# A change to a kernel

A Trainium2 kernel in Tile. Each change is traced through the code before it is run; then its result is given, and at the end why.

## The inputs

From the reference program:

~~~python
kernel_name = 'mk_perceiver_d2_seqx_r2_9e5c8c'
~~~

The reference program's inputs, by name, type and shape:

~~~text
x: float32 [8, 64, 512]
ctx_1024: float32 [8, 1601, 512]
mask_BxS2_bf1: bool [8, 1601]
L0_xattn_Wq: float32 [1024, 512]
L0_xattn_Wkv: float32 [2048, 512]
L0_xattn_Wout: float32 [512, 1024]
L0_xattn_b_out: float32 [512]
L0_attn_q_w: float32 [1024, 512]
L0_attn_k_w: float32 [256, 512]
L0_attn_v_w: float32 [256, 512]
L0_attn_o_w: float32 [512, 1024]
L0_attn_dw_r: float32 [512, 1, 7]
L0_attn_pw_r: float32 [512, 512]
L0_attn_dw_i: float32 [512, 1, 7]
L0_attn_pw_i: float32 [512, 512]
L0_attn_gate_w: float32 [512, 512]
L0_attn_alpha_raw: float32 [1]
L0_ffn_W_proj: float32 [512, 512]
L0_ffn_b_proj: float32 [512]
L0_ffn_W_gate: float32 [512, 8]
L0_ffn_W1: float32 [8, 512, 2048]
L0_ffn_b1: float32 [8, 2048]
L0_ffn_ln1_g: float32 [8, 2048]
L0_ffn_ln1_b: float32 [8, 2048]
L0_ffn_W2: float32 [8, 2048, 512]
L0_ffn_b2: float32 [8, 512]
L0_ffn_ln_g: float32 [512]
L0_ffn_ln_b: float32 [512]
L1_xattn_Wq: float32 [512, 512]
L1_xattn_bq: float32 [512]
L1_xattn_Wk: float32 [512, 512]
L1_xattn_bk: float32 [512]
L1_xattn_Wv: float32 [512, 512]
L1_xattn_bv: float32 [512]
L1_xattn_Wp: float32 [512, 512]
L1_xattn_bp: float32 [512]
L1_xattn_q_gamma: float32 [32]
L1_xattn_q_beta: float32 [32]
L1_xattn_k_gamma: float32 [32]
L1_xattn_k_beta: float32 [32]
L1_attn_Wq: float32 [512, 512]
L1_attn_Wk: float32 [512, 512]
L1_attn_Wv: float32 [512, 512]
L1_attn_u: float32 [16, 32]
L1_attn_v: float32 [16, 32]
L1_attn_Wo: float32 [512, 512]
L1_attn_bo: float32 [512]
L1_ffn_w1: float32 [2048, 512]
L1_ffn_b1: float32 [2048]
L1_ffn_w2: float32 [512, 2048]
L1_ffn_b2: float32 [512]
~~~

## The kernel

This version passes the check below. Parts that the changes do not touch are left out, as marked.

~~~python
from contextlib import ExitStack
import numpy as np
import concourse.bass as bass
import concourse.tile as tile
from concourse import mybir
from concourse.bass import ds, ts
from concourse.masks import make_identity
F32 = mybir.dt.float32
BF16 = mybir.dt.bfloat16
U8 = mybir.dt.uint8
AF = mybir.ActivationFunctionType
ALU = mybir.AluOpType
AX = mybir.AxisListType
PSUM = bass.MemoryType.PSUM
DRAM = bass.MemoryType.DRAM
P = 128
B, S, D = 8, 64, 512
# ... lines 18 to 20 left out
KT = [(k, min(P, NKV - k)) for k in range(0, NKV, P)]
KC = [(k, min(512, NKV - k)) for k in range(0, NKV, 512)]
NG = 8
FMAX = float(np.finfo(np.float32).max)
EPS = 1e-5
MAGIC = 1.5 * 2.0**23
class Ctx:
    def __init__(self, tc, pool):
        self.tc = tc
        self.nc = nc = tc.nc
        self.turn = 0
        self.ident = pool.tile([P, P], F32, tag="ident", name="ident")
        make_identity(nc, self.ident)
        self.nhalf = pool.tile([P, 16], F32, tag="nhalf", name="nhalf")
        nc.gpsimd.memset(self.nhalf, -0.5)
# ... lines 36 to 41 left out
    def rsqrt(self, out, in_, scale, eps, tmp):
        self.nc.vector.tensor_scalar(tmp, in_, scale, eps, ALU.mult, ALU.add)
        self.nc.gpsimd.tensor_tensor(out, tmp, self.nhalf[:, : out.shape[-1]], ALU.pow)
    def layernorm(self, pool, x, out):
# ... lines 46 to 54 left out
        for t in range(NT):
            nc.vector.tensor_scalar(
                out[:, t, :], x[:, t, :], mv[:, t, 0:1], rstd[:, t : t + 1], ALU.subtract, ALU.mult
# ... lines 58 to 65 left out
def bcast_rows(ap, n=P):
    return ap.unsqueeze(0).partition_broadcast(n) if ap.ndim == 1 else ap.partition_broadcast(n)
MASKED = -(2.0**126)
H2 = P // 2
NK = len(KT)
TAIL, LAST = KT[-1][1], NK - 1
HALF = NG // 2 * P
QH = HALF // 2
NPAIR = LAST // 2
# ... lines 75 to 82 left out
def l0_xattn(K, x, d, ternary):
    tc, nc = K.tc, K.nc
    with ExitStack() as es:
        wp = es.enter_context(tc.tile_pool(name="a_w", bufs=1))
        cp = es.enter_context(tc.tile_pool(name="a_ctx", bufs=NPAIR))
        dp = es.enter_context(tc.tile_pool(name="a_d", bufs=1, space=DRAM))
        ps_x = es.enter_context(tc.tile_pool(name="a_ps_x", bufs=2, space=PSUM))
        ps_y = es.enter_context(tc.tile_pool(name="a_ps_y", bufs=2, space=PSUM))
        ps_z = es.enter_context(tc.tile_pool(name="a_ps_z", bufs=2, space=PSUM))
# ... lines 92 to 94 left out
        ones = wp.tile([P, H2], F32, tag="ones", name="ones")
        nc.gpsimd.memset(ones, 1.0)
        ctxT_tail = wp.tile([P, DC, P], F32, tag="ctxT_tail", name="ctxT_tail")
        nc.gpsimd.memset(ctxT_tail, 0.0)
        ctx_tail = wp.tile([P, D], F32, tag="ctx_tail", name="ctx_tail")
        bias = wp.tile([P, B, NK], F32, tag="bias", name="bias")
        qk_all = dp.tile([B, P, DC, NG, 2, S], F32, tag="qk_all", name="qk_all")
# ... lines 102 to 106 left out
        def load_columns(b):
            pairs = []
            for i in range(NPAIR):
                q = cp.tile([P, 7, QH], F32, tag="pair", name="ctxT")
                for j in range(2):
                    nc.sync.dma_start(
                        q[:, ds(2 * j, 2), :].rearrange("p h (c n) -> p (h c) n", n=P),
                        d["ctxT"][b, :, ts(2 * i + j, P)].rearrange("(c p) n -> p c n", p=P),
                    )
                Quarters.left(nc, q)
                pairs.append(q)
            return pairs
        def load_rows(b):
            pairs = []
            for i in range(NPAIR):
                q = cp.tile([P, 7, QH], F32, tag="pair", name="ctx")
                for j in range(2):
                    nc.sync.dma_start(
                        q[:, 0:4, :].rearrange("p (h j) n -> p j h n", j=2)[:, j],
                        d["ctx"][b, ts(2 * i + j, P), :].rearrange("p (h n) -> p h n", n=QH),
                    )
                Quarters.left(nc, q)
                pairs.append(q)
            return pairs
        def load_tails(b):
            nc.sync.dma_start(
                ctxT_tail[:, :, :TAIL], d["ctxT"][b, :, LAST * P :].rearrange("(c p) n -> p c n", p=P)
            )
            nc.sync.dma_start(ctx_tail[:TAIL], d["ctx"][b, LAST * P :, :])
        def right_of(qk):
            t = wp.tile([P, 4, 2, QH], F32, tag="qt", name="qt")
            b11, b12 = qk[:, 0:2, :QH], qk[:, 0:2, QH:]
            b21, b22 = qk[:, 2:4, :QH], qk[:, 2:4, QH:]
            nc.gpsimd.tensor_sub(t[:, 0], b12, b11)
            nc.gpsimd.tensor_sub(t[:, 1], b22, t[:, 0])
            nc.gpsimd.tensor_sub(t[:, 2], b22, b12)
            nc.gpsimd.tensor_sub(t[:, 3], b21, t[:, 1])
            return t
        def queries_of(b, half):
            qk = wp.tile([P, DC, HALF], F32, tag="qk", name="qk")
            nc.sync.dma_start(
                qk.rearrange("p c n -> p c n"),
                qk_all[b, :, :, ts(half, NG // 2)].rearrange("p c g h q -> p c (g h q)"),
            )
            return qk, right_of(qk)
        with tc.tile_pool(name="a_q", bufs=1) as qp, tc.tile_pool(name="a_st", bufs=3) as stp:
            wqT = qp.tile([P, DC, 1024], F32, tag="wqT", name="wqT")
            wk = qp.tile([P, NG, D], F32, tag="wk", name="wk")
            xn = qp.tile([P, NT, D], F32, tag="xn", name="xn")
            xnT = qp.tile([P, DC, B * S], F32, tag="xnT", name="xnT")
            qT = qp.tile([P, NG, B * S], F32, tag="qT", name="qT")
# ... lines 158 to 161 left out
            m8 = qp.tile([B * NK, P], U8, tag="m8", name="m8")
            m32 = qp.tile([B * NK, P], F32, tag="m32", name="m32")
            nc.gpsimd.memset(m8, 0)
            for b in range(B):
                nc.scalar.dma_start(
                    m8[b * NK : b * NK + LAST, :], d["mask"][b, : LAST * P].rearrange("(k p) -> k p", p=P)
                )
                nc.scalar.dma_start(m8[b * NK + LAST : (b + 1) * NK, :TAIL], d["mask"][b : b + 1, LAST * P :])
            load_tails(0)
            ctxT = load_columns(0)
# ... lines 172 to 175 left out
            for g in range(NG):
                ps = bank([P, B * S], "q_ps")
                for c in range(DC):
                    nc.tensor.matmul(ps, lhsT=wqT[:, c, ts(g, P)], rhs=xnT[:, c, :], start=c == 0, stop=c == DC - 1)
                nc.scalar.mul(qT[:, g, :], ps, 64**-0.5)
            qk = wp.tile([P, DC, HALF], F32, tag="qk", name="qk")
            for g in range(0, NG, 2):
                for c in range(DC):
                    stage = stp.tile([P, B, 2, 2, S], F32, tag="stage", name="stage")
                    for i in range(2):
                        pair = [bank([P, B, S], "qk_ps") for _ in range(2)]
                        for h in range(2):
                            nc.tensor.matmul(
                                pair[h].rearrange("p b q -> p (b q)"),
                                lhsT=wk[ds(h * H2, H2), g + i, ts(c, P)],
                                rhs=qT[ds(h * H2, H2), g + i, :],
# ... lines 192 to 194 left out
                        for h in range(2):
                            K.copy(stage[:, :, i, h, :], pair[h])
                    if g < NG // 2:
                        nc.gpsimd.tensor_copy(
                            qk[:, c, ds(g * P, 2 * P)], stage[:, 0].rearrange("p g h q -> p (g h q)")
                        )
                    b0 = 1 if g < NG // 2 else 0
                    nc.sync.dma_start(
                        qk_all[b0:, :, c, g : g + 2].rearrange("b p g h q -> p b (g h q)"),
                        stage[:, b0:].rearrange("p b g h q -> p b (g h q)"),
                    )
            now = qk, right_of(qk)
            nc.vector.tensor_copy(m32, m8)
            ps = ps_m.tile([P, B * NK], F32, tag="mm", name="m_ps")
            nc.tensor.transpose(ps, m32, K.ident[: B * NK, : B * NK])
            nc.vector.tensor_scalar(
                bias.rearrange("p b k -> p (b k)"), ps, 1.0, -MASKED, ALU.subtract, ALU.mult
            )
            for t in range(NT):
                nc.vector.tensor_add(x[:, t, :], x[:, t, :], bo)
# ... lines 215 to 229 stand in the diff
            def add(self, mul, take):
                x_, y_, z_ = (
                    pool.tile([P, HALF], F32, tag=tag, name=f"{tag}_ps")[:, :QH]
                    for pool, tag in ((ps_x, "x"), (ps_y, "y"), (ps_z, "z"))
                )
                p1 = tp.tile([P, QH], F32, tag="p1", name="p1")
                u2 = tp.tile([P, QH], F32, tag="u2", name="u2")
                p5 = tp.tile([P, QH], F32, tag="p5", name="p5")
                mul(x_, 1, True)
                take.p1(p1, x_)
                self.seventh()
                mul(z_, 5, True)
                take.p5(p5, z_)
                mul(y_, 2, True)
                take.c11(y_, p1)
                self.fourth()
                mul(x_, 6, False)
                take.u2(u2, x_)
                mul(z_, 3, False)
                take.c12(z_, u2)
                self.before = mul, take, x_, p5
            def seventh(self):
                if self.before:
                    mul, take, x_, p5 = self.before
                    mul(x_, 7, False)
                    take.c22(x_, p5)
            def fourth(self):
                if self.before:
                    mul, take, x_, _ = self.before
                    mul(x_, 4, False)
                    take.c21(x_)
                self.before = None
            def end(self):
# ... lines 263 to 270 stand in the diff
            p1 = u2 = p5 = keep
            def sum(self, j, n, ps, other):
                nc.vector.scalar_tensor_tensor(
                    self.s[:, self.k + j, ts(n, QH)], ps, self.bias[j], other, ALU.add, ALU.add
                )
            def c11(self, ps, p1):
                self.sum(0, 0, ps, p1)
            def c12(self, ps, u2):
                self.sum(0, 1, ps, u2)
            def c22(self, ps, p5):
# ... lines 281 to 289 stand in the diff
            }
            ps = ps_m.tile([P, HALF], F32, tag="mm", name="s_ps")
            for c in range(DC):
                nc.tensor.matmul(ps, lhsT=ctxT_tail[:, c, :], rhs=qk[:, c, :], start=c == 0, stop=c == DC - 1)
            nc.scalar.activation(s[:, LAST, :], ps, AF.Identity, bias=bias[:, b, LAST : LAST + 1], scale=1.0)
            run = Run()
            for i in range(NPAIR):
                def mul(ps, n, start, i=i):
                    for e in range(2):
                        nc.tensor.matmul(
                            ps,
                            lhsT=ctxT[i][:, Quarters.LEFT[n], ts(e, P)],
                            rhs=right[n][:, e, :],
                            start=start and e == 0,
# ... lines 304 to 324 stand in the diff
            top = tp.tile([P, 4], F32, tag="top", name="top")
            nc.vector.tensor_reduce(top, ps, AX.X, ALU.max)
            ps = ps_m.tile([P, HALF], F32, tag="mm", name="top_ps")
            for i in range(4):
# ... lines 329 to 343 stand in the diff
            def of(self, h, n):
                return self.a[:, 2 * h + self.m, ts(n, QH)]
            def keep(self, out, ps, h, n):
                if self.first:
                    nc.scalar.copy(out, ps)
                else:
                    nc.vector.tensor_add(out, ps, self.of(h, n))
# ... lines 351 to 354 left out
            def p5(self, out, ps):
                if self.first:
                    w = ps_m.tile([P, HALF], F32, tag="mm", name="w_ps")[:, :QH]
# ... lines 358 to 362 left out
            def c11(self, ps, p1):
                if self.first:
                    self.tail(ps, 0, 0, False)
                nc.vector.tensor_add(self.of(0, 0), ps, p1)
            def c12(self, ps, u2):
                if self.first:
                    self.tail(ps, 0, 1, False)
                nc.vector.tensor_add(self.of(0, 1), ps, u2)
            def c22(self, ps, p5):
                nc.vector.tensor_add(self.of(1, 1), ps, p5)
            def c21(self, ps):
                if self.first:
                    self.tail(ps, 1, 0, False)
# ... lines 376 to 395 stand in the diff
                            nc.tensor.matmul(
                                ps,
                                lhsT=ctx[pair][:, Quarters.LEFT[n], ts(m, P)],
                                rhs=right[n][:, i, :],
                                start=start and i == 0,
                                stop=i == 2,
                                skip_group_check=not start,
                            )
                    def tail(ps, h, n, start, m=m):
                        nc.tensor.matmul(
                            ps,
                            lhsT=ctx_tail[:TAIL, ts(2 * h + m, P)],
                            rhs=s[:TAIL, LAST, ts(n, QH)],
                            start=start,
                            stop=True,
                            skip_group_check=not start,
                        )
                    run.add(mul, Mixed(a, m, part == 0, tail))
# ... lines 414 to 426 stand in the diff
            for g in range(NG // 2):
                for c in range(DC):
                    for h in range(2):
                        nc.tensor.matmul(
                            ps[ds(h * H2, H2), g, :],
                            lhsT=wvT[:, c, ds((half * (NG // 2) + g) * P + h * H2, H2)],
                            rhs=a5[:, c, g, h, :],
                            start=c == 0,
                            stop=c == DC - 1,
                        )
# ... lines 437 to 475 stand in the diff
PADL = NHIGH + KS - 1
def fourier_constants():
    n = np.arange(S)
    f = np.arange(S // 2 + 1)
    ang = 2 * np.pi * ((f[:, None] * n[None, :]) % S) / S
    fwd = np.stack([np.cos(ang), -np.sin(ang)])
# ... lines 482 to 488 left out
    for b in range(2):
        at = slice(b * NHIGH, (b + 1) * NHIGH)
        for part in range(2):
            conv[b, :, part, b, KS - 1 :] = fwd[part, NLOW:].T
            high[b, :, part, at] = fwd[part, NLOW:].T
            ihigh[part, at, b, :] = inv[part, NLOW:]
            mean[b, :, part, at] = 1.0 / S
    low = np.zeros((B, S, B, 2, NLOW))
    ilow = np.zeros((B, 2, NLOW, B, S))
    for b in range(B):
        for part in range(2):
            low[b, :, b, part] = fwd[part, :NLOW].T
            ilow[b, part, :, b] = inv[part, :NLOW]
    group = np.arange(64) // NLOW
    apart = np.where(group[:, None] == group[None, :], 0.0, -FMAX)
    f32 = {
# ... lines 505 to 509 left out
        "c_ilow": ilow.reshape(64, B * S),
# ... lines 511 to 513 left out
def l0_attn(K, x, d, after_loads):
    tc, nc = K.tc, K.nc
    with ExitStack() as es:
        wp = es.enter_context(tc.tile_pool(name="b_w", bufs=1))
# ... lines 518 to 540 left out
        nc.sync.dma_start(raw, d["L0a_alpha"].unsqueeze(0).partition_broadcast(64))
# ... lines 542 to 545 left out
        ps = pm.tile([P, D], F32, tag="mm", name="xl_ps")
# ... lines 547 to 550 left out
        ps = pm.tile([P, DC, 64], F32, tag="mm", name="xlT_ps")
# ... lines 552 to 557 left out
        qb = bp.tile([P, NG, P], F32, tag="qb", name="qb")
        nc.gpsimd.memset(qb, 0.0)
        ps = pm.tile([P, NG, 64], F32, tag="mm", name="q_ps")
        for g in range(NG):
# ... lines 562 to 565 left out
        for h in range(2):
            r = ds(64 * h, 64)
            nc.scalar.mul(qb[r, :, ds(64 * h, 64)], ps[r], 64**-0.5)
        kT = bp.tile([P, 4, 64], F32, tag="kT", name="kT")
        ps = pm.tile([P, 4, 64], F32, tag="mm", name="k_ps")
# ... lines 571 to 577 left out
        ps = pm.tile([P, 256], F32, tag="mm", name="v_ps")
# ... lines 579 to 595 left out
        s = bp.tile([P, NG, 64], F32, tag="s", name="s")
        ps = pm.tile([P, NG, 64], F32, tag="mm", name="s_ps")
        for g in range(NG):
            nc.tensor.matmul(ps[:, g, :], lhsT=qb[:, g, :], rhs=kT[:, g // 2, :], start=True, stop=True)
        nc.vector.tensor_add(s, ps, apart.unsqueeze(1).to_broadcast([P, NG, 64]))
        rs = softmax_rows(K, rp, s)
        p = pairs_attend(
            K, bp, pm, s, rs, [v[:, ds(64 * (g // 2), 64)] for g in range(NG)], 64, shared=True
        )
        pT = bp.tile([P, 4, P], F32, tag="pT", name="pT")
        ps = pm.tile([P, 4, P], F32, tag="mm", name="pT_ps")
# ... lines 607 to 610 left out
        nc.vector.tensor_scalar(alpha[:, 1:2], alpha[:, 0:1], -1.0, 1.0, ALU.mult, ALU.add)
        fused = bp.tile([64, D], F32, tag="fused", name="fused")
        nc.vector.tensor_scalar_mul(fused, xl, alpha[:, 1:2])
        ps = pm.tile([P, D], F32, tag="mm", name="a_ps")
        for n in range(8):
            nc.tensor.matmul(
                ps[:64],
                lhsT=pT[:, n // 2, ds(64 * (n % 2), 64)],
# ... lines 619 to 622 left out
        nc.vector.scalar_tensor_tensor(fused, ps[:64], alpha[:, 0:1], fused, ALU.mult, ALU.add)
        z = bp.tile([P, DC, NT, 2, 64], F32, tag="z", name="z")
        nc.gpsimd.memset(z, 0.0)
        for c in range(DC):
            for part in range(2):
                y = rp.tile([P, B, NHIGH], F32, tag="y", name="y")
                src = xc[:, c, part].rearrange("p t b l -> p (t b) l")
                for j in range(KS):
                    w = dw[:, c, part, j : j + 1]
                    if j == 0:
                        nc.vector.tensor_scalar_mul(y, src[:, :, ds(j, NHIGH)], w)
                    else:
                        nc.vector.scalar_tensor_tensor(y, src[:, :, ds(j, NHIGH)], w, y, ALU.mult, ALU.add)
                nc.scalar.activation(
                    z[:, c, :, part, : 2 * NHIGH], y.rearrange("p (t b) l -> p t (b l)", b=2), AF.Gelu
# ... lines 638 to 683 left out
        ps = psum.tile([P, 4, P], F32, tag="mm", name="pa_t")
# ... lines 685 to 688 left out
    ps = psum.tile([P, NG, 64], F32, tag="mm", name="pa_ps")
# ... lines 690 to 693 left out
def own_heads(K, o, ps, rs, e, shared=False):
# ... lines 695 to 713 left out
class Experts:
    MORE = 2
    def __init__(self, K, pool, d):
        self.K, self.pool, self.d = K, pool, d
        self.more = None
        self.held = {}
# ... lines 720 to 735 left out
        self.held[e] = w1, w2
def l0_ffn(K, x, d, experts):
    tc, nc = K.tc, K.nc
    with ExitStack() as es:
        wp = es.enter_context(tc.tile_pool(name="c_w", bufs=1))
        bp = es.enter_context(tc.tile_pool(name="c_b", bufs=1))
        lp = es.enter_context(tc.tile_pool(name="c_l", bufs=2))
        experts.more = es.enter_context(tc.tile_pool(name="c_m", bufs=experts.MORE))
        ph = es.enter_context(tc.tile_pool(name="c_psh", bufs=4, space=PSUM))
        pt = es.enter_context(tc.tile_pool(name="c_pst", bufs=2, space=PSUM))
# ... lines 746 to 752 left out
        before = weight("c_before", [P, P], d["c_before"])
        slot = weight("c_slot", [P, P], d["c_slot"])
# ... lines 755 to 760 left out
        ones = wp.tile([P, P], F32, tag="ones", name="ones")
# ... lines 762 to 765 left out
        with tc.tile_pool(name="c_q", bufs=1) as qp:
# ... lines 767 to 787 left out
            top = qp.tile([P, NT], F32, tag="top", name="top")
# ... lines 789 to 836 left out
        class Hidden:
            def __init__(self, e, got):
                self.e, (self.tok, self.b1, self.b2) = e, got
                self.w1, self.w2 = experts.held.pop(e)
                self.h = rp.tile([P, HID], F32, tag="h", name="h")
                self.st = rp.tile([P, 4, 6], F32, tag="st", name="st")
                self.hT = rp.tile([P, 16, CAP], F32, tag="hT", name="hT")
# ... lines 844 to 859 left out
            def turn(self, n):
                ps = pt.tile([P, 4, CAP], F32, tag="t", name="hT_ps")
                for i in range(4):
                    f = 4 * n + i
                    nc.tensor.transpose(ps[:, i, :], self.h[:, ts(f, P)], K.ident)
                    nc.scalar.activation(
                        self.hT[:, f, :], ps[:, i, :], AF.Gelu,
                        bias=be1[:, self.e, f : f + 1], scale=g1[:, self.e, f : f + 1],
# ... lines 868 to 876 left out
        now, after = Hidden(0, gather(0)), gather(1)
# ... lines 878 to 880 left out
        for e in range(E_):
# ... lines 882 to 894 left out
            now = then
# ... lines 896 to 931 left out
def l1_xattn(K, x, d):
    tc, nc = K.tc, K.nc
    NK = len(KT)
    with ExitStack() as es:
        wp = es.enter_context(tc.tile_pool(name="d_w", bufs=1))
        cp = es.enter_context(tc.tile_pool(name="d_c", bufs=5))
        rp = es.enter_context(tc.tile_pool(name="d_r", bufs=3))
        ps_s = es.enter_context(tc.tile_pool(name="d_ps_s", bufs=3, space=PSUM))
# ... lines 940 to 950 left out
            t = cp.tile([P, DC, CK[-1][1]], F32, tag="ctxT", name="ctxT")
# ... lines 952 to 956 left out
        ctxT = [load(0, i) for i in range(4)]
# ... lines 958 to 962 left out
        wo = chunked(wp, "L1x_Wp")
# ... lines 964 to 967 left out
        ones = wp.tile([P, 64], F32, tag="ones", name="ones")
# ... lines 969 to 983 left out
        ps = ps_t.tile([P, DC], F32, tag="t", name="bk_ps")
        nc.tensor.matmul(ps, lhsT=center, rhs=bk, start=True, stop=True)
        nc.vector.tensor_copy(bk, ps)
        def project_keys(ctxT, c, r):
            sums = None
            for i, (k0, n) in enumerate(CK):
# ... lines 990 to 997 left out
                if i % 2 == 0:
                    sums = [sq]
# ... lines 1000 to 1011 left out
                rows = last_sums if g else rp.tile([P, 384], F32, tag="sums", name="sums", bufs=2)
# ... lines 1013 to 1035 left out
        ps = ps_m.tile([P, D], F32, tag="mm", name="bo_ps")
# ... lines 1037 to 1041 left out
        with tc.tile_pool(name="d_q", bufs=1) as qp, tc.tile_pool(name="d_l", bufs=2) as lp:
# ... lines 1043 to 1072 left out
        tp = es.enter_context(tc.tile_pool(name="d_t", bufs=2))
# ... lines 1074 to 1083 left out
        def scores(b, c, r):
            s = sp.tile([P, 2, NK, P], F32, tag="s", name="s")
            for k0 in range(0, NK, 4):
                n = min(4, NK - k0)
                pair = [ps_s.tile([P, 4, P], F32, tag="s", name="s_ps") for _ in range(2)]
                for i in range(n):
                    for j in range(2):
                        rows = ds(64 * j, 64)
                        nc.tensor.matmul(
                            pair[j][:, i, :],
                            lhsT=kT[c][rows, ts(k0 + i, P)],
                            rhs=qb[rows, c, b].rearrange("p h q -> p (h q)"),
                            start=True,
                            stop=True,
                        )
                for j in range(2):
                    out = s[:, j, ds(k0, n), :].rearrange("p k (h q) -> p k h q", h=2)
                    in_ = pair[j][:, :n, :].rearrange("p k (h q) -> p k h q", h=2)
                    by = r[:, ds(k0, n), ds(2 * j, 2)].unsqueeze(3).to_broadcast([P, n, 2, S])
                    if k0 + n < NK:
                        nc.vector.tensor_mul(out, in_, by)
                    else:
                        nc.vector.scalar_tensor_tensor(out, in_, past[:, 0:1], by, ALU.add, ALU.mult)
            return s
        def fold(s, op, out):
            t = tp.tile([P, 2, 6, P], F32, tag="fold", name="fold", bufs=1)
            nc.vector.tensor_tensor(t, s[:, :, 0:6, :], s[:, :, 6:12, :], op)
            nc.vector.tensor_tensor(t[:, :, 0:3, :], t[:, :, 0:3, :], t[:, :, 3:6, :], op)
            nc.vector.tensor_tensor(out, t[:, :, 0, :], t[:, :, 1, :], op)
            nc.vector.tensor_tensor(t[:, :, 3, :], t[:, :, 2, :], s[:, :, 12, :], op)
            nc.vector.tensor_tensor(out, out, t[:, :, 3, :], op)
        def softmax(s):
            m = tp.tile([P, 2, P], F32, tag="m", name="m")
            fold(s, ALU.max, m)
            ps = ps_t.tile([P, 2, P], F32, tag="t", name="m_ps")
            for j in range(2):
                nc.tensor.transpose(ps[:, j, :], m[:, j, :], K.ident)
            top = tp.tile([P, 2], F32, tag="top", name="top")
            nc.vector.tensor_reduce(top, ps, AX.X, ALU.max)
            ps = ps_t.tile([P, 2, P], F32, tag="t", name="top_ps")
            for j in range(2):
                nc.tensor.matmul(
                    ps[:, j, :], lhsT=top[:, j : j + 1].to_broadcast([P, P]), rhs=K.ident, start=True, stop=True
                )
            for j in range(2):
                nc.vector.tensor_sub(s[:, j], s[:, j], ps[:, j, :].unsqueeze(1).to_broadcast([P, NK, P]))
                nc.scalar.activation(s[:, j], s[:, j], AF.Exp)
            total = tp.tile([P, 2, P], F32, tag="total", name="total")
            fold(s, ALU.add, total)
            return total
        def attend(c, s, total, acc, rs):
            for k in range(NK):
                for j in range(2):
                    nc.tensor.matmul(
                        acc[ds(64 * j, 64), c, :],
                        lhsT=v[:, k, ds(c * P + 64 * j, 64)],
                        rhs=s[:, j, k, :],
                        start=k == 0,
                        stop=k == NK - 1,
                    )
            ps = ps_t.tile([P, P], F32, tag="t", name="sum_ps")
            for j in range(2):
                nc.tensor.matmul(ps[ds(64 * j, 64)], lhsT=ones, rhs=total[:, j, :], start=True, stop=True)
            nc.vector.reciprocal(rs[:, c, :], ps)
        def project_out(t, oT):
            ps = ps_m.tile([P, D], F32, tag="mm", name="out_ps")
            for c in range(DC):
                nc.tensor.matmul(
                    ps,
                    lhsT=oT[:, c].rearrange("p b q -> p (b q)"),
                    rhs=wo[:, c, :],
                    start=c == 0,
                    stop=c == DC - 1,
                )
            nc.vector.tensor_add(x[:, t, :], x[:, t, :], ps)
        oT = None
        for b in range(B):
            more = b + 1 < B
# ... lines 1162 to 1165 left out
            s, total = [None] * DC, [None] * DC
# ... lines 1167 to 1200 left out
            if b % 2 == 0:
                oT = tp.tile([P, DC, 2, S], F32, tag="oT", name="oT", bufs=1)
            for i in range(4):
                r, own = ds(DH * i, DH), ds(64 * (i % 2), 64)
                nc.vector.tensor_mul(oT[r, :, b % 2, :], acc[r, :, own], rs[r, :, own])
            ctxT, r_of = after, r_next
        project_out(NT - 1, oT)
# ... lines 1208 to 1213 left out
def l1_attn(K, x, d, while_shifting):
    tc, nc = K.tc, K.nc
    with ExitStack() as es:
        wp = es.enter_context(tc.tile_pool(name="e_w", bufs=1))
# ... lines 1218 to 1220 left out
        qp = tc.tile_pool(name="e_q", bufs=1)
# ... lines 1222 to 1231 left out
        wk, wv, wo = chunked("L1a_Wk"), chunked("L1a_Wv"), chunked("L1a_Wo")
        bo = weight("L1a_bo", [P, D], bcast_rows(d["L1a_bo"]))
        shift = dp.tile([B, 2, DC, 2, S * (S + 1)], F32, tag="shift", name="shift")
        xT = wp.tile([P, DC, B * S], F32, tag="xT", name="xT")
        qu = wp.tile([P, DC, B, 2, S], F32, tag="qu", name="qu")
        qv = q_pool.tile([P, DC, B, 2, S], F32, tag="qv", name="qv")
# ... lines 1238 to 1244 left out
        for c in range(DC):
            ps = pm.tile([P, B * S], F32, tag="mm", name="q_ps")
            for i in range(DC):
                nc.tensor.matmul(ps, lhsT=wq[:, i, ts(c, P)], rhs=xT[:, i, :], start=i == 0, stop=i == DC - 1)
            for i in range(4):
                r = ds(DH * i, DH)
                q = ps[r].rearrange("p (b q) -> p b q", b=B)
                nc.scalar.activation(
                    qv[r, c, :, i % 2, :], q, AF.Identity, bias=uvs[r, 1, c : c + 1], scale=DH**-0.5
                )
                nc.vector.tensor_scalar(
                    qu[r, c, :, i % 2, :], q, uv[r, 0, c : c + 1], DH**-0.5, ALU.add, ALU.mult
                )
        def of_pairs(t, qb, rhs, name):
            halves = [pm.tile([P, DC, 2, S], F32, tag="mm", name=name) for _ in range(2)]
            for c in range(DC):
                for b in range(2):
                    for j in range(2):
                        r = ds(64 * j, 64)
# ... lines 1264 to 1271 left out
        for t in range(NT):
# ... lines 1273 to 1277 left out
            for b in range(2):
                for h in range(2):
                    nc.sync.dma_start(
                        shift[2 * t + b, :, :, h, :].rearrange("j c (q k) -> q (j c) k", k=S + 1),
                        y[ds(64 * h, 64), :, :, b, :].rearrange("q j c k -> q (j c) k"),
# ... lines 1283 to 1286 left out
        kT = bp.tile([P, DC, B * S], F32, tag="kT", name="kT")
        v = bp.tile([P, NT, D], F32, tag="v", name="v")
        shifted = []
        for t in range(NT):
            z = bp.tile([P, 2, 2, DC, S], F32, tag=f"z{t}", name=f"z{t}")
            for b in range(2):
                for h in range(2):
                    nc.sync.dma_start(
                        z[ds(64 * h, 64), b].rearrange("q j c k -> q (j c) k"),
                        shift[2 * t + b, :, :, h, S:].rearrange("j c (q k) -> q (j c) k", k=S),
                    )
            shifted.append(z)
        for c in range(DC):
            ps = pm.tile([P, B * S], F32, tag="mm", name="k_ps")
# ... lines 1301 to 1308 left out
        def probabilities(t):
            z = shifted[t].rearrange("p b j c k -> p j c b k")
            p = rp.tile([P, 2, DC, 2, S], F32, tag="p", name="p")
            halves = of_pairs(t, qu, lambda r, c, b: kT[r, c, ds(b * S, S)], "s_ps")
# ... lines 1313 to 1316 left out
            wide = m.unsqueeze(2).to_broadcast([P, 16, S])
            nc.vector.tensor_reduce(m, rows, AX.X, ALU.max)
            nc.vector.tensor_sub(rows, rows, wide)
            nc.scalar.activation(rows, rows, AF.Exp)
            nc.vector.tensor_reduce(m, rows, AX.X, ALU.add)
# ... lines 1322 to 1332 left out
        def attend(t, pT):
            o = [pm.tile([P, DC, 2, S], F32, tag="mm", name="o_ps") for _ in range(2)]
            for c in range(DC):
                for j in range(2):
                    for b in range(2):
                        r = ds(64 * b, 64)
                        nc.tensor.matmul(
                            o[b][ds(64 * j, 64), c].rearrange("p h q -> p (h q)"),
                            lhsT=v[r, t, ds(c * P + 64 * j, 64)],
                            rhs=pT[r, j, c, :],
                            start=True,
                            stop=True,
                        )
            oT = rp.tile([P, DC, 2, S], F32, tag="oT", name="oT")
            for b in range(2):
                for i in range(4):
                    r = ds(DH * i, DH)
                    (nc.vector.tensor_copy if i % 2 else nc.scalar.copy)(oT[r, :, b, :], o[b][r, :, i % 2, :])
            return oT
        def out(t, oT):
            ps = pm.tile([P, D], F32, tag="mm", name="out_ps")
            for c in range(DC):
                nc.tensor.matmul(
                    ps,
                    lhsT=oT[:, c].rearrange("p b q -> p (b q)"),
                    rhs=wo[:, c, :],
# ... lines 1359 to 1364 left out
        for t in range(NT):
            if t + 1 < NT:
                p[t + 1] = probabilities(t + 1)
            out(t, attend(t, turn(p[t])))
class TernaryWeights:
    PIECES = 16
    def __init__(self, K, pool, memory, d):
# ... lines 1372 to 1377 stand in the diff
        self.w1_out = memory.tile([P, DC, HID], BF16, tag="w1_out", name="w1_out")
        self.w2_out = memory.tile([P, HID // P, D], BF16, tag="w2_out", name="w2_out")
        self.from_ = [d["L1f_w1T"][ts(i // 2, P), ts(i % 2, 1024)] for i in range(8)]
        self.from_ += [d["L1f_w2T"][ts(i, 256), :].rearrange("(c p) n -> p c n", p=P) for i in range(8)]
        self.to = [self.w1_out[:, i // 2, ts(i % 2, 1024)] for i in range(8)]
        self.to += [self.w2_out[:, ts(i, 2), :] for i in range(8)]
    def pass_by(self, pool, i):
        w = pool.tile([P, 1024], F32, tag="wraw", name="wraw")
# ... lines 1386 to 1389 left out
    def measure(self, pool, i):
        w = self.pass_by(pool, i)
        self.nc.scalar.activation(w, w, AF.Abs, accum_out=self.part[:, i // 8, i % 8 : i % 8 + 1])
    def scales(self, ps, ones):
        nc = self.nc
        nc.tensor.matmul(
            ps, lhsT=ones.to_broadcast([P, P]), rhs=self.part.rearrange("p n c -> p (n c)"), start=True, stop=True
        )
        nc.vector.tensor_reduce(self.size, ps.rearrange("p (n c) -> p n c", c=8), AX.X, ALU.add)
        nc.vector.tensor_scalar(self.size, self.size, 1.0 / (HID * D), 1e-5, ALU.mult, ALU.max)
        nc.vector.reciprocal(self.scale, self.size)
    def round(self, pool, i):
# ... lines 1402 to 1410 stand in the diff
        self.w1 = pool.tile([P, DC, HID], BF16, tag="w1q", name="w1q")
        self.w2 = pool.tile([P, HID // P, D], BF16, tag="w2q", name="w2q")
        for c in range(4):
            nc.sync.dma_start(self.w1[:, c, :], self.w1_out[:, c, :])
        for c in range(4):
            nc.sync.dma_start(self.w2[:, ts(c, 4), :], self.w2_out[:, ts(c, 4), :])
def rms_levels(K, pool, y, scratch, out):
# ... lines 1418 to 1422 left out
    scale = pool.tile([P, 1], F32, tag="rl_scale", name="rl_scale")
# ... lines 1424 to 1427 left out
    nc.vector.tensor_scalar(am, am, rms, 1e-5, ALU.mult, ALU.max)
    nc.vector.reciprocal(scale, am)
    nc.vector.tensor_scalar_mul(scale, scale, 127.0)
    nc.vector.tensor_scalar_mul(level, am, 1.0 / 127.0)
    nc.vector.tensor_scalar(y, y, rms, scale, ALU.mult, ALU.mult)
    nc.vector.tensor_scalar(out, y, MAGIC, MAGIC, ALU.add, ALU.subtract)
    return level
def l1_ffn(K, x, d, w):
    tc, nc = K.tc, K.nc
    with ExitStack() as es:
        wp = es.enter_context(tc.tile_pool(name="f_w", bufs=1))
        rp = es.enter_context(tc.tile_pool(name="f_r", bufs=2))
        ph = es.enter_context(tc.tile_pool(name="f_psh", bufs=4, space=PSUM))
        pt = es.enter_context(tc.tile_pool(name="f_pst", bufs=2, space=PSUM))
# ... lines 1442 to 1448 left out
        def first(t):
# ... lines 1450 to 1454 left out
            ps = pt.tile([P, 4, P], BF16, tag="t", name="xT_ps")
# ... lines 1456 to 1459 left out
            for n in range(4):
# ... lines 1461 to 1465 left out
                nc.vector.scalar_tensor_tensor(
                    h[:, ts(n, 512)], ps, level, b1[:, ts(n, 512)], ALU.mult, ALU.add
# ... lines 1468 to 1473 left out
        def second(t, hq, level):
            hT = rp.tile([P, 16, P], BF16, tag="hT", name="hT")
            for n in range(4):
                ps = pt.tile([P, 4, P], BF16, tag="t", name="hT_ps")
# ... lines 1478 to 1484 left out
            nc.vector.scalar_tensor_tensor(o, ps, level, b2, ALU.mult, ALU.add)
            nc.vector.tensor_add(o, o, x[:, t, :])
            nc.sync.dma_start(d["out"][ts(t, P), :], o)
        before = None
        for t in range(NT):
            got = first(t)
            if before is not None:
                second(t - 1, *before)
            before = got
        second(NT - 1, *before)
def program(tc, d):
    nc = tc.nc
    with tc.tile_pool(name="const", bufs=1) as cp, tc.tile_pool(name="memory", bufs=1, space=DRAM) as memory:
        K = Ctx(tc, cp)
        x = cp.tile([P, NT, D], F32, tag="x", name="x")
        nc.sync.dma_start(x, d["x"].rearrange("(t p) d -> p t d", p=P))
        w = TernaryWeights(K, cp, memory, d)
        l0_xattn(K, x, d, w)
        with tc.tile_pool(name="experts", bufs=4) as ep:
# ... lines 1504 to 1507 left out
        with tc.tile_pool(name="ternary", bufs=1) as tp:
            l1_attn(K, x, d, lambda: w.load(tp))
            l1_ffn(K, x, d, w)
def pair_rows(w, groups, e):
    n = NG // groups
    return w.reshape(groups, n, 2, e, D).transpose(0, 2, 1, 3, 4).reshape(groups, 2, n * e, D)
def layout(i):
# ... lines 1515 to 1520 left out
    return {
        "x": i["x"].reshape(B * S, D),
        "ctx": i["ctx_1024"],
        "ctxT": i["ctx_1024"].transpose(0, 2, 1),
# ... lines 1525 to 1528 left out
        "L0x_Wo": i["L0_xattn_Wout"].T,
# ... lines 1530 to 1558 left out
        "c_center": (np.eye(P) - np.kron(np.eye(P // DH), np.ones((DH, DH))) / DH).astype(np.float32),
# ... lines 1560 to 1592 left out
~~~

## The check

Each version is built for the chip and then run in the instruction-level simulator with its race detector on. The run must end, and the outputs must be finite and agree with the reference within bounds. A version can fail by a data race, a semaphore race, a deadlock, NaN or inf, wrong values, a read of memory that it has not written, or a refusal by the build. The simulator fills memory that was never written with NaN and refuses most reads of bytes that still belong to an earlier tile. Tile gives a tile its slot at its first write; tiles of one tag take their slots in the order in which the code first writes them, while other ready work may be reordered; a deadlock over slots is found when the kernel is built.

## Change 1, to the kernel above

~~~diff
--- before.py
+++ after.py
@@ -215,15 +215,15 @@
         sp = es.enter_context(tc.tile_pool(name="a_s", bufs=2))
         tp = es.enter_context(tc.tile_pool(name="a_t", bufs=2))
         zp = es.enter_context(tc.tile_pool(name="a_z", bufs=1))
-        def aside(b):
-            if b in (1, 2):
-                for i in range(8):
-                    ternary.measure(zp, 8 * (b - 1) + i)
-            if b == 3:
+        def aside(step):
+            if 1 <= step < 7:
+                for i in range(3 * (step - 1), min(3 * step, 16)):
+                    ternary.measure(zp, i)
+            if step == 7:
                 ternary.scales(ps_m.tile([P, 16], F32, tag="mm", name="w_ps"), ones[:, 0:1])
-            if 3 <= b < 7:
-                for i in range(4):
-                    ternary.round(zp, 4 * (b - 3) + i)
+            if 7 <= step < 15:
+                for i in range(2):
+                    ternary.round(zp, 2 * (step - 7) + i)
         class Run:
             def __init__(self):
                 self.before = None
@@ -263,8 +263,8 @@
                 self.seventh()
                 self.fourth()
         class Scores:
-            def __init__(self, s, b, i):
-                self.s, self.k = s, 2 * i
+            def __init__(self, s, m, b, i):
+                self.s, self.m, self.k = s, m, 2 * i
                 self.bias = [bias[:, b, 2 * i + j : 2 * i + j + 1] for j in range(2)]
             def keep(self, out, ps):
                 nc.scalar.copy(out, ps)
@@ -281,9 +281,12 @@
                 self.sum(1, 1, ps, p5)
             def c21(self, ps):
                 nc.scalar.activation(self.s[:, self.k + 1, :QH], ps, AF.Identity, bias=self.bias[1], scale=1.0)
+                for k in (self.k, self.k + 1):
+                    nc.vector.tensor_max(self.m, self.m if k else self.s[:, LAST, :], self.s[:, k, :])
         def scores(b, qkt, ctxT):
             qk, qt = qkt
             s = sp.tile([P, NK, HALF], F32, tag="s", name="s")
+            m = tp.tile([P, HALF], F32, tag="m", name="m")
             right = {
                 1: qk[:, 0:2, :QH], 2: qk[:, 2:4, :QH], 3: qk[:, 2:4, QH:],
                 4: qt[:, 3], 5: qt[:, 0], 6: qt[:, 1], 7: qt[:, 2],
@@ -304,21 +307,10 @@
                             stop=e == 1,
                             skip_group_check=not start,
                         )
-                run.add(mul, Scores(s, b, i))
+                run.add(mul, Scores(s, m, b, i))
             run.end()
-            return s
-        def fold(s, q, op, out):
-            t = tp.tile([P, NPAIR, QH], F32, tag="fold", name="fold", bufs=1)
-            nc.vector.tensor_tensor(t, s[:, 0:6, q], s[:, 6:12, q], op)
-            nc.vector.tensor_tensor(t[:, 0:3, :], t[:, 0:3, :], t[:, 3:6, :], op)
-            nc.vector.tensor_tensor(out, t[:, 0, :], t[:, 1, :], op)
-            nc.vector.tensor_tensor(out, out, t[:, 2, :], op)
-        def softmax(s):
-            m = tp.tile([P, HALF], F32, tag="m", name="m")
-            for i in range(2):
-                q = ts(i, QH)
-                fold(s, q, ALU.max, m[:, q])
-                nc.vector.tensor_max(m[:, q], m[:, q], s[:, LAST, q])
+            return s, m
+        def top_of(m):
             ps = ps_m.tile([P, 4, P], F32, tag="mm", name="m_ps")
             for i in range(4):
                 nc.tensor.transpose(ps[:, i, :], m[:, ts(i, P)], K.ident)
@@ -329,15 +321,28 @@
                 nc.tensor.matmul(
                     ps[:, ts(i, P)], lhsT=top[:, i : i + 1].to_broadcast([P, P]), rhs=K.ident, start=True, stop=True
                 )
+            return ps
+        def softmax(s, top):
+            parts = []
+            for k in (LAST, *range(0, LAST, 2)):
+                n = min(2, NK - k)
+                nc.vector.tensor_sub(s[:, k : k + n], s[:, k : k + n], top.unsqueeze(1).to_broadcast([P, n, HALF]))
+                nc.scalar.activation(s[:, k : k + n], s[:, k : k + n], AF.Exp)
+                if k in (4, 10):
+                    by = s[:, k - 4 : k + 2, :].rearrange("p (i j) q -> p j i q", j=2)
+                    b11, b12 = by[:, 0, :, :QH], by[:, 0, :, QH:]
+                    b21, b22 = by[:, 1, :, :QH], by[:, 1, :, QH:]
+                    t = tp.tile([P, 4, 3, QH], F32, tag="pt", name="pt")
+                    nc.vector.tensor_sub(t[:, 0], b12, b11)
+                    nc.vector.tensor_sub(t[:, 1], b22, t[:, 0])
+                    nc.vector.tensor_sub(t[:, 2], b22, b12)
+                    nc.vector.tensor_sub(t[:, 3], b21, t[:, 1])
+                    parts.append({1: b11, 2: b21, 3: b22, 4: t[:, 3], 5: t[:, 0], 6: t[:, 1], 7: t[:, 2]})
             total = tp.tile([P, HALF], F32, tag="total", name="total")
-            for i in range(4):
-                q = ts(i, P)
-                nc.vector.tensor_sub(s[:, :, q], s[:, :, q], ps[:, q].unsqueeze(1).to_broadcast([P, NK, P]))
-                nc.scalar.activation(s[:, :, q], s[:, :, q], AF.Exp)
-            for i in range(2):
-                q = ts(i, QH)
-                fold(s, q, ALU.add, total[:, q])
-            return total
+            for k in range(1, LAST):
+                nc.vector.tensor_add(total, total if k > 1 else s[:, 0, :], s[:, k, :])
+            nc.vector.tensor_add(total[:TAIL], total[:TAIL], s[:TAIL, LAST, :])
+            return parts, total
         class Mixed:
             def __init__(self, a, m, first, tail):
                 self.a, self.m, self.first, self.tail = a, m, first, tail
@@ -376,20 +381,12 @@
                     nc.scalar.copy(self.of(1, 0), ps)
                 else:
                     nc.vector.tensor_add(self.of(1, 0), ps, self.of(1, 0))
-        def attend(half, s, total, ctx, o):
+        def attend(half, s, soft, ctx, o):
             a = tp.tile([P, DC, HALF], F32, tag="a", name="a", bufs=1)
+            parts, total = soft
             run = Run()
-            for part in range(2):
+            for part, right in enumerate(parts):
                 pairs = range(3 * part, 3 * part + 3)
-                by = s[:, 6 * part : 6 * part + 6, :].rearrange("p (i j) q -> p j i q", j=2)
-                b11, b12 = by[:, 0, :, :QH], by[:, 0, :, QH:]
-                b21, b22 = by[:, 1, :, :QH], by[:, 1, :, QH:]
-                t = tp.tile([P, 3, 3, QH], F32, tag="pt", name="pt")
-                nc.vector.tensor_sub(t[:, 0], b12, b11)
-                nc.vector.tensor_sub(t[:, 1], b22, t[:, 0])
-                nc.vector.tensor_sub(b12, b22, b12)
-                nc.vector.tensor_sub(t[:, 2], b21, t[:, 1])
-                right = {1: b11, 2: b21, 3: b22, 4: t[:, 2], 5: t[:, 0], 6: t[:, 1], 7: b12}
                 for m in range(2):
                     def mul(ps, n, start, m=m, pairs=pairs, right=right):
                         for i, pair in enumerate(pairs):
@@ -414,13 +411,9 @@
             run.end()
             a5 = a.rearrange("p c (g h q) -> p c g h q", h=2, q=S)
             total4 = total.rearrange("p (g h q) -> p g h q", h=2, q=S)
-            tail4 = s[:TAIL, LAST, :].rearrange("p (g h q) -> p g h q", h=2, q=S)
             sums = ps_m.tile([P, NG // 2, S], F32, tag="mm", name="sum_ps")
             for h in range(2):
-                nc.tensor.matmul(sums[ds(h * H2, H2)], lhsT=ones, rhs=total4[:, :, h, :], start=True, stop=False)
-                nc.tensor.matmul(
-                    sums[ds(h * H2, H2)], lhsT=ones[:TAIL], rhs=tail4[:, :, h, :], start=False, stop=True
-                )
+                nc.tensor.matmul(sums[ds(h * H2, H2)], lhsT=ones, rhs=total4[:, :, h, :], start=True, stop=True)
             rs = tp.tile([P, NG // 2, S], F32, tag="rs", name="rs")
             nc.vector.reciprocal(rs, sums)
             ps = ps_m.tile([P, NG // 2, S], F32, tag="mm", name="v_ps")
@@ -437,39 +430,42 @@
             nc.vector.tensor_mul(o[:, ts(half, NG // 2)], ps, rs)
         def project_out(t, o):
             ps = ps_m.tile([P, D], F32, tag="mm", name="o_ps")
-            for h in range(2):
-                w = tp.tile([P, 3, 3, QH], F32, tag="pt", name="wo").rearrange("p i j q -> p (i j q)")
-                w = w[:, : NG // 2 * D].rearrange("p (g n) -> p g n", n=D)
-                nc.sync.dma_start(w, d["L0x_Wo"][ts(h, NG // 2 * P), :].rearrange("(g p) n -> p g n", p=P))
-                for i in range(NG // 2):
-                    g = h * (NG // 2) + i
+            for k in range(0, NG, 3):
+                n = min(3, NG - k)
+                w = cp.tile([P, 7, QH], F32, tag="pair", name="wo")[:, : 2 * n, :]
+                w = w.rearrange("p (g h) n -> p g (h n)", h=2)
+                nc.sync.dma_start(w, d["L0x_Wo"][ds(k * P, n * P), :].rearrange("(g p) n -> p g n", p=P))
+                for i in range(n):
+                    g = k + i
                     nc.tensor.matmul(
                         ps, lhsT=o[:, g].rearrange("p b q -> p (b q)"), rhs=w[:, i, :], start=g == 0, stop=g == NG - 1
                     )
             nc.vector.tensor_add(x[:, t, :], x[:, t, :], ps)
-        o = None
-        first = scores(0, now, ctxT)
-        totals = [softmax(first), None]
-        for b in range(B):
-            more = b + 1 < B
-            if b % 2 == 0:
-                o = tp.tile([P, NG, 2, S], F32, tag="o", name="o", bufs=1)
-            second = scores(b, queries_of(b, 1), load_columns(b))
-            attend(0, first, totals[0], load_rows(b), o[:, :, b % 2, :])
-            totals[1] = softmax(second)
-            aside(b)
-            ctx = None
-            if more:
-                nc.sync.dma_start(
-                    ctxT_tail[:, :, :TAIL], d["ctxT"][b + 1, :, LAST * P :].rearrange("(c p) n -> p c n", p=P)
-                )
-                first = scores(b + 1, queries_of(b + 1, 0), load_columns(b + 1))
-            attend(1, second, totals[1], load_rows(b), o[:, :, b % 2, :])
-            if more:
-                nc.sync.dma_start(ctx_tail[:TAIL], d["ctx"][b + 1, LAST * P :, :])
-                totals[0] = softmax(first)
-            if b % 2:
-                project_out(b // 2, o)
+        o = tp.tile([P, NG, 2, S], F32, tag="o", name="o", bufs=1)
+        before = None
+        for step in range(2 * B + 1):
+            if step < 2 * B:
+                b, half = divmod(step, 2)
+                if step:
+                    now, ctxT = queries_of(b, half), load_columns(b)
+                    if half == 0:
+                        nc.sync.dma_start(
+                            ctxT_tail[:, :, :TAIL], d["ctxT"][b, :, LAST * P :].rearrange("(c p) n -> p c n", p=P)
+                        )
+                s, m = scores(b, now, ctxT)
+                top = top_of(m)
+            if before:
+                b0, half0 = divmod(step - 1, 2)
+                attend(half0, *before, load_rows(b0), o[:, :, b0 % 2, :])
+                if half0 and b0 + 1 < B:
+                    nc.sync.dma_start(ctx_tail[:TAIL], d["ctx"][b0 + 1, LAST * P :, :])
+            if step < 2 * B:
+                before = s, softmax(s, top)
+            aside(step)
+            if step and step % 4 == 0:
+                project_out(step // 4 - 1, o)
+                if step < 2 * B:
+                    o = tp.tile([P, NG, 2, S], F32, tag="o", name="o", bufs=1)
 NLOW = 4
 NHIGH = 29
 KS = 7
@@ -1372,6 +1368,8 @@
         nc = self.nc = K.nc
         self.ident = pool.tile([P, P], BF16, tag="identq", name="identq")
         nc.vector.tensor_copy(self.ident, K.ident)
+        self.down = pool.tile([P, 1], F32, tag="wdown", name="wdown")
+        nc.gpsimd.memset(self.down, -MAGIC)
         self.part = pool.tile([P, 2, 8], F32, tag="wpart", name="wpart")
         self.size = pool.tile([P, 2], F32, tag="wsize", name="wsize")
         self.scale = pool.tile([P, 2], F32, tag="wscale", name="wscale")
@@ -1402,9 +1400,9 @@
         nc, n = self.nc, i // 8
         w = self.pass_by(pool, i)
         q = pool.tile([P, 1024], BF16, tag="wq", name="wq")
-        nc.vector.tensor_scalar(w, w, self.scale[:, n : n + 1], 1.0, ALU.mult, ALU.min)
-        nc.vector.tensor_scalar(w, w, -1.0, MAGIC, ALU.max, ALU.add)
-        nc.vector.tensor_scalar_sub(q, w, MAGIC)
+        nc.vector.tensor_scalar(w, w, self.scale[:, n : n + 1], MAGIC, ALU.mult, ALU.add)
+        nc.scalar.activation(q, w, AF.Identity, bias=self.down, scale=1.0)
+        nc.vector.tensor_scalar(q, q, 1.0, -1.0, ALU.min, ALU.max)
         nc.sync.dma_start(self.to[i], self.shaped(q, i))
     def load(self, pool):
         nc = self.nc
~~~

### Trace

1. Hunks in order.
 - `aside(step)`: spreads `measure`, `scales` and `round` over steps 1 to 14. Touches `a_z` and one `ps_m` tile.
 - `Scores`: gains `m`, and `c21` adds two `tensor_max`. `m` is allocated in `scores`.
 - `fold` goes, and `softmax` splits into `top_of(m)`, which returns a PSUM tile, and `softmax(s, top)`. That one builds `pt` as [P,4,3,QH] and a running `total`.
 - `attend` takes `soft`. The tail sums matmul is dropped.
 - `project_out` draws `wo` from tag `pair` in `cp`, three groups at a time.
 - The main loop becomes 17 steps. `o` has bufs=1.
 - `TernaryWeights`: new `down` [P,1], and `round` uses ScalarE and clamps last.

2. Constants. The old `fold` reads 0:6 and 6:12 and the old `softmax` reads `LAST` beside it, so NK=13, LAST=12, NPAIR=6. HALF=512, QH=256, DC=4, NT=4.

3. `aside`. Step 1 gives i=0,1,2, step 5 gives 12,13,14, and step 6 gives range(15,16). All 16 parts are measured. Step 7 runs `scales`, then rounds 0 and 1, and step 14 rounds 14 and 15. Each `round` follows `scales` and all 16 are done. Closed.

4. Are all four blocks written when `c21` takes the maximum? For pair i, `c11` and `c12` run in `add(i)`. `c22` runs in `seventh` and `c21` in `fourth`, both in `add(i+1)` or in `end`, always in that order. `c21` writes `s[:, k+1, :QH]` first and then runs `for k in (self.k, self.k + 1)`. So rows k and k+1 are complete. k=0 occurs only for i=0 and starts from `s[:, LAST, :]`, which was written by the activation before the run. For i=5, k=10 and 11 come through `run.end()`. The maximum therefore covers 13 rows. Rows past TAIL hold 0 + bias, where `m8` is memset to 0, which gives -2^126 and is neutral. Every byte of `m` is written at k=0. Closed.

5. `top_of` returns the PSUM tile `ps` of tag "mm". It is read in `softmax` only after `attend` of the previous step. x, y and z take 6 banks, so `ps_m` has at most 2; its own line is left out. During `attend` the tag also serves `w_ps` (twice, while `self.first`), `sum_ps` and `v_ps`. Can these lock against the held `top`? `w_ps` is drained in `p5`, `sums` ends at `nc.vector.reciprocal(rs, sums)` and `v_ps` ends at the `tensor_mul`. Each needs one slot at a time, so one free slot is enough.
 If slots turned strictly, the second `w_ps` would wait for the `tensor_sub` instructions that read `top`. Those need only `s` and `top`, nothing from `attend`, and ready work may be reordered. No cycle forms through `top` in either case.

6. `softmax` loop: k = 12 (n=1), 0, 2, 4, then the first part, then 6, 8, 10 and the second part. At k=4 `by` is `s[:, 0:6]`; at k=10 it is `s[:, 6:12]`. All those rows have been through exp. Shapes are [P,n,512] against the broadcast `top`. Only one input is in PSUM, which the Trainium skill's PSUM page allows for VectorE; it warns only about two.

7. Operands of the seven products. Old: 4 = b21-t1, 5 = t0, 6 = t1, 7 = b22-b12 in place. New: `t[:, 3]`, `t[:, 0]`, `t[:, 1]`, `t[:, 2]`, with `t[:, 2]` = b22-b12. The values agree. `b12` is no longer overwritten, which matters because `total` is now summed after it from `s[:, k, :]` with the original values. k=1 starts from `s[:, 0, :]`, k runs to 11, and `total[:TAIL]` adds the tail. That equals the two old matmuls, so one matmul with start and stop both True is right. The two h groups write partitions 0-63 and 64-127, which are different quadrants. Closed.

8. Slots of `pt` and `total` (bufs=2). In step n, `attend(n-1)` reads both `pt` tiles before `softmax(n)` writes new ones. `total(n-1)` is last read in `attend(n-1)`. `s` has 2 slots: `s(n+1)` needs `s(n-1)` freed, whose last readers are the products and `tail` in `attend(n-1)`, in step n. No cycle.

9. Tag `pair`, 6 slots. Order at step 4: columns(4) x6, rows(3) x6, wo x3, then columns(5) x6. columns(4) are freed by `scores`. rows(3) are freed by `attend`, which runs before `project_out` and needs no `wo`. `wo` is freed by matmuls that need `o` and an `o_ps` slot, and `top` has been read by then. No cycle.

10. `wo` shapes. n=3: `[:, :6, :]` becomes [P,3,512] and rows 0-383. k=3 gives rows 384-767. k=6 has n=2: `[:, :4, :]` and rows 768-1023. g runs 0 to 7, with start at g==0 and stop at g==7. The destination dims step only inside a partition. Closed.

11. Main loop. Step 0: scores(0,0) with the staged `now`, top, and no attend. Step 1: b=0, half=1, with queries from g 4..7, which were stored with `b0 = 0`; `attend` runs half 0 of b=0. Step 2: `ctxT_tail` loads b=1, then scores(1,0), attend half 1 of b=0, and then `ctx_tail` loads b=1. Both halves of a batch thus see their own tails. Step 4: attend of (1,1) fills `o[:, :, 1]`, then `project_out(0)` and a new `o`. Step 8: (3,1), `project_out(1)`. Step 16: (7,1), `project_out(3)`, no new `o`. At step 16 there is no scores, and `before` still holds step 15. The unpacking `attend(half0, *before, ...)` gives `s` and `(parts, total)`, matching the signature. `mul` captures `right=right` by default, so the deferred products 7 and 4 use the correct part.

12. `round`. `w*scale + MAGIC` rounds to the nearest integer in fp32. ScalarE adds `down` = -MAGIC; the Trainium skill's ScalarE page says scale and bias are one single-rounding fused multiply-add, so the result is an exact small integer. bf16 holds it for the ratios of a weight to its mean magnitude. Clamping to [-1,1] after rounding equals clamping before. `down` is memset in the constructor before any use, and as a [P,1] bias it is legal. The in-place clamp overlaps its input exactly rather than partially. Closed.

13. Space. `pt` grows by 2 x 3072 = 6144 B, and the removed `fold` was 6 x 256 x 4 = 6144 B. The net is zero, plus `wdown` at 32 B. The printed tiles of the attention phase, including a `wvT` of about 16384 B, add to: const about 9200, a_w about 39600, a_ctx 43008, a_s 53248, a_t 53312, a_z 6144, together about 204500. The limit is about 208 KiB. Some tiles are left out, so the exact total cannot be formed, but growth is 32 B.

14. Weighing. No printed line gives a fault. The riskiest new access is the read of `top` in PSUM after a whole `attend` that uses the same tag. It closes on `w_ps`, `sum_ps` and `v_ps` being live one at a time, and on the subtractions depending only on `s` and `top`. The residual risks are the unseen `ps_m` line and the 32 B in other phases. The forecast is a pass.

Verdict before the run: it passes the check (chance of passing: 87 in 100).

### Result

The version passed the check. It also gave the right result on a Trainium2 chip.

## Why change 1 passed

A near version deadlocked:

~~~text
DeadlockException: Deadlock detected!
Tile wraw_4424 (needed by I-4425, InstDMACopy from kernel.py::1383) is waiting for a slot of tag 'wraw' (without tag= or offset=, a tile's tag is its name) of pool 'a_z' (bufs=1); all of that tag's slots are held by wraw_4417.
Tile qk_3387 (needed by I-3388, InstDMACopy from kernel.py::147) is waiting for a slot of tag 'qk' (without tag= or offset=, a tile's tag is its name) of pool 'a_w' (bufs=1); all of that tag's slots are held by qk_2868.
Tile wo_2854 (needed by I-2855, InstDMACopy from kernel.py::436) is waiting for a slot of tag 'pt' of pool 'a_t' (bufs=2); all of that tag's slots are held by pt_2815, pt_2826.
[cut]
~~~

From that version to this one:

~~~diff
--- before.py
+++ after.py
@@ -431,10 +431,11 @@
         def project_out(t, o):
             ps = ps_m.tile([P, D], F32, tag="mm", name="o_ps")
-            for h in range(2):
-                w = tp.tile([P, 4, 3, QH], F32, tag="pt", name="wo").rearrange("p i j q -> p (i j q)")
-                w = w[:, : NG // 2 * D].rearrange("p (g n) -> p g n", n=D)
-                nc.sync.dma_start(w, d["L0x_Wo"][ts(h, NG // 2 * P), :].rearrange("(g p) n -> p g n", p=P))
-                for i in range(NG // 2):
-                    g = h * (NG // 2) + i
+            for k in range(0, NG, 3):
+                n = min(3, NG - k)
+                w = cp.tile([P, 7, QH], F32, tag="pair", name="wo")[:, : 2 * n, :]
+                w = w.rearrange("p (g h) n -> p g (h n)", h=2)
+                nc.sync.dma_start(w, d["L0x_Wo"][ds(k * P, n * P), :].rearrange("(g p) n -> p g n", p=P))
+                for i in range(n):
+                    g = k + i
                     nc.tensor.matmul(
                         ps, lhsT=o[:, g].rearrange("p b q -> p (b q)"), rhs=w[:, i, :], start=g == 0, stop=g == NG - 1
~~~

The place most open to a cycle is `project_out`, which runs after `softmax(s, top)` has written both `pt` tiles for the next step's `attend`. At step 4 those tiles fill tag `pt` (bufs=2) and stay in use until step 5. The kept line is `w = cp.tile([P, 7, QH], F32, tag="pair", name="wo")`. The `pair` tiles ahead of it come from `load_columns` and `load_rows`. Their readers, `scores` and `attend`, stand earlier in step 4 and need no `wo`, so slots come free.

The near version drew `wo` from `pt`, and its message says so: `wo_2854` waits, with `pt_2815, pt_2826` holding all slots. Those are released by the next `attend`. That `attend` first writes `w_ps` on tag "mm", behind `o_ps` in first-write order, and `o_ps` is first written by a matmul that needs `wo`. This closing leg is likely, since the message does not name it. The wait of `qk_3387` on `qk_2868` fits, because `s_ps` also queues behind `o_ps`.

The kernel before the change kept `wo` on `pt` safely, because `attend` wrote and read `pt` itself before `project_out`.

The deciding rule comes from the check's text: a slot is given at first write, and one tag's tiles are first written in code order. The near build gave no program.

The trace in hindsight. The forecast was right. Step 9 decided it: the `pair` order at step 4 is six columns, six rows, three `wo`, and each holder's last reader stands before `project_out` and needs no `wo`. Step 8 closes `pt` for the softmax tiles, though no step says that `wo` had to leave that tag. Recounted: `pt` grows 2 x 3072 = 6144 B, `fold` frees 6 x 256 x 4 = 6144 B, and the listed phase sum is about 204500 B. Step 5 rests on left-out lines for the `ps_m` pool and the body of `p5`, and step 13 on left-out tiles. The pass settles both: the build found room and no cycle through `top`. The chip run was right as well.

To carry over. When a change makes tiles of a tag live on into the next loop step, check every other tile drawn from that tag in between. Confirm that the held tiles' readers do not queue, through a second tag's first-write order, behind the tile that is waiting.
